# A change to a kernel

A Trainium2 kernel in raw Bass. Each change is traced through the code before it is run; then its result is given, and at the end why.

## The inputs

From the reference program:

~~~python
kernel_name = 'mk_adj_ffn_d2_adj_r2_054f98'
~~~

The reference program's inputs, by name, type and shape:

~~~text
x: float32 [64, 128, 128]
adj: int32 [64, 128, 128]
L0_gnn_W: float32 [128, 128]
L0_gnn_a: float32 [256]
L0_ffn_router_w1: float32 [128, 64]
L0_ffn_router_b1: float32 [64]
L0_ffn_router_w2: float32 [64, 6]
L0_ffn_router_b2: float32 [6]
L0_ffn_expert_w1: float32 [6, 128, 128]
L0_ffn_expert_b1: float32 [6, 128]
L0_ffn_expert_w2: float32 [6, 128, 128]
L0_ffn_expert_b2: float32 [6, 128]
L0_ffn_expert_w3: float32 [6, 128, 128]
L0_ffn_expert_b3: float32 [6, 128]
L1_gnn_W: float32 [128, 128]
L1_gnn_a: float32 [256, 1]
L1_ffn_Wr: float32 [128, 8]
L1_ffn_br: float32 [8]
L1_ffn_W1: float32 [8, 128, 256]
L1_ffn_b1: float32 [8, 256]
L1_ffn_W2: float32 [8, 256, 128]
L1_ffn_b2: float32 [8, 128]
L1_ffn_gamma: float32 [128]
L1_ffn_beta: float32 [128]
~~~

## The kernel

This version passes the check below. Parts that the changes do not touch are left out, as marked.

~~~python
import concourse.bass as bass
from concourse import mybir
F32 = mybir.dt.float32
F32R = mybir.dt.float32r
BF16 = mybir.dt.bfloat16
I32 = mybir.dt.int32
U32 = mybir.dt.uint32
ALU = mybir.AluOpType
ACT = mybir.ActivationFunctionType
AX = mybir.AxisListType.X
P = 128
NG = 64
GG = 4
N = NG // GG
GW = GG * P
E0 = 6
RH = 64
# ... lines 18 to 33 left out
LEAD = {"norm0": 3, "attn0": 2, "route": 1, "experts": 0, "attn1": -1, "pool": -2}
# ... lines 35 to 45 left out
def norm_stage(nc, name):
# ... lines 47 to 59 left out
    st["xn_ready"] = nc.alloc_semaphore(name + "_xn_ready")
# ... lines 61 to 71 left out
def norm_root(st, p, eps, minus_half, g, rstd_used):
    p.wait_ge(st["var_ready"], g + 1)
    p.tensor_tensor(st["vare"][:, :], st["mv"][:, :, 1], eps[:, :], ALU.add).then_inc(st["vare_ready"], 1)
    p.wait_ge(st["vare_ready"], g + 1)
    need(p, rstd_used, g)
    p.tensor_tensor(st["rstd"][:, :], st["vare"][:, :], minus_half[:, :], ALU.pow).then_inc(st["rstd_ready"], 1)
# ... lines 78 to 83 left out
def norm_apply_act(st, a, dst, src, g):
    a.wait_ge(st["shift_step"], 2 * g + 2)
    for t in range(GG):
        last = a.activation(dst(t), src(t), ACT.Identity, bias=st["shift"][:, t:t + 1],
                            scale=st["rstd"][:, t:t + 1])
    last.then_inc(st["xn_ready"], 1)
def norm_apply(st, v, dst, src, g):
# ... lines 91 to 94 left out
    last.then_inc(st["xn_ready"], 1)
def attn_stage(nc, name, bank, parts):
# ... lines 97 to 99 left out
    def sem(what):
        return nc.alloc_semaphore(name + "_" + what)
# ... lines 102 to 140 left out
    st["x_ready"] = sem("x_ready")
# ... lines 142 to 186 left out
def attn_act_rows(st, a, g):
    a.wait_ge(st["rows_done"], g + 1)
    need(a, st["z_done"], g)
    a.activation(st["rows"][:, :], st["bank"].bitcast(BF16)[:, 0:P], ACT.Copy).then_inc(st["rows_ready"], 1)
def attn_act_z(st, a, g):
    a.wait_ge(st["z_done"], g + 1)
    need(a, st["x_ready"], g)
    a.activation(st["lk"][:, :], st["bank"][:, :], ACT.Copy).then_inc(st["z_ready"], 1)
def attn_act_exp(st, a, g):
# ... lines 196 to 198 left out
    for t in range(GG):
        s = slice(t * P, (t + 1) * P)
        last = a.activation(st["pr"][:, s], st["lk"][:, s], ACT.Exp, bias=st["nm"][:, t:t + 1])
    last.then_inc(st["pr_ready"], 1)
def attn_act_prT(st, a, g):
    a.wait_ge(st["prT_done"], g + 1)
    need(a, st["x_ready"], g)
    a.activation(st["prT"][:, :], st["bank"][:, :], ACT.Copy).then_inc(st["prT_ready"], 1)
def attn_act_elu(st, a, g):
# ... lines 208 to 210 left out
    a.activation(st["lk"][:, :], st["lk"][:, :], ACT.Relu, bias=1.0, scale=-1.0).then_inc(st["yneg_ready"], 1)
# ... lines 212 to 237 left out
def attn_dve_negative(st, v, x, const_ready, g):
# ... lines 239 to 241 left out
    v.tensor_tensor(x[:, cols(g)], st["prT"][:, :], st["lk"][:, :], ALU.subtract).then_inc(st["x_ready"], 1)
# ... lines 243 to 252 left out
def attn_pool_negative(st, p, x, const_ready, g):
# ... lines 254 to 257 left out
    p.tensor_tensor(x[:, cols(g)], st["prT"][:, :], st["lk"][:, :], ALU.subtract).then_inc(st["x_ready"], 1)
def build(nc, A, out):
    def sb(name, shape, dt=F32):
        return nc.alloc_sbuf_tensor(name, shape, dt)
    def sem(name):
        return nc.alloc_semaphore(name)
    bank = [nc.alloc_psum_tensor("bank%d" % b, [P, GW], F32)[:, :] for b in range(4)]
    wide = nc.alloc_psum_tensor("wide", [P, 4 * GW], F32)
    bank += [wide[:, b * GW:(b + 1) * GW] for b in range(4)]
    b_h2, b_h1, b_out, b_pool, b_at0, b_parts, b_at1, b_misc = bank
# ... lines 268 to 272 left out
    late_z = [b_h2[:, lane[0]], b_out[:, lane[1]]]
    late_parts = [b_at0[:, 0:2 * STRIDE].rearrange("p (t c) -> p t c", t=2),
                  b_misc[:, 0:2 * STRIDE].rearrange("p (t c) -> p t c", t=2)]
# ... lines 276 to 285 left out
    minus_half = sb("minus_half", [P, GG])
    minus_one = sb("minus_one", [P, GG])
    eps = sb("eps", [P, GG])
# ... lines 289 to 292 left out
    at0 = attn_stage(nc, "at0", b_at0, at0_parts)
    at1 = attn_stage(nc, "at1", b_at1, at1_parts)
    rn = norm_stage(nc, "route")
# ... lines 296 to 298 left out
    xnTh = sb("xnTh", [P, 2, GW], F32R)
    xnTl = sb("xnTl", [P, 2, GW], F32R)
    rw1h = sb("rw1h", [P, RH], F32R)
    rw1l = sb("rw1l", [P, RH], F32R)
    rb1 = sb("rb1", [RH, 1])
    rh = sb("rh", [RH + 1, GW])
    rw2 = sb("rw2", [RH + 1, E0])
# ... lines 306 to 309 left out
    w2 = sb("w2", [P, E0, P])
    w3 = sb("w3", [P, E0, P])
    b1 = sb("b1", [P, E0])
    b2 = sb("b2", [P, E0])
# ... lines 314 to 361 left out
    hid = [at0["lk"], at0["pr"], p_xn, w2[:, 0:GG, :].rearrange("p a d -> p (a d)")]
# ... lines 363 to 371 left out
    small_loaded = sem("small_loaded")
# ... lines 373 to 389 left out
    xnTh_ready = sem("xnTh_ready")
    xnTl_ready = sem("xnTl_ready")
    rh_done = sem("rh_done")
    rh_ready = sem("rh_ready")
# ... lines 394 to 440 left out
    def rounds(eng, body, end=N - 4):
        for i in range(-3, 3):
            body(i, i)
        with eng.Fori(3, end, 2) as i:
            body(i, 3)
            body(i + 1, 4)
        for i in range(end + 1, N + 2):
            body(i, i)
    def chosen(engine, first, count):
        return nc.values_load_multi_w_load_instructions(
            gidx[0:1, bass.ds(first * 2, 2 * count)], engines=(engine,), min_val=0, max_val=E1 - 1,
            skip_runtime_bounds_check_because="clamped to these bounds where gidx is written")[1]
    def live(stage, i0, shift=0):
        return 0 <= i0 + LEAD[stage] + shift < N
    def last(i0):
        return i0 == N - 1 - LEAD["pool"]
    def newest(i, i0, stage):
        lead = LEAD[stage] + 1
# ... lines 459 to 461 left out
    with nc.Block() as block:
        @block.sync
        def _(sp):
            xg = A["x"].rearrange("(g t) p d -> g p t d", t=GG)
            ag = A["adj"].rearrange("(g t) p d -> g p t d", t=GG)
            def load_late():
                w2d = A["L1_ffn_W2"].rearrange("e (c f) d -> f e c d", c=FC)
                for c in range(FC):
                    sp.dma_start(W2[:, :, c * P:(c + 1) * P], w2d[:, :, c, :]).then_inc(late_loaded, 16)
                with nc.allow_non_contiguous_dma(reason="bias columns, once"):
                    for c in range(FC):
                        sp.dma_start(b1col[:, c, :], A["L1_ffn_b1"][:, c * P:(c + 1) * P].rearrange("e p -> p e"))\
                            .then_inc(late_loaded, 16)
                sp.dma_start(b2e[:, :], A["L1_ffn_b2"]).then_inc(late_loaded, 16)
                sp.dma_start(wr[:, :], A["L1_ffn_Wr"]).then_inc(late_loaded, 16)
                sp.dma_start(br[:, :], A["L1_ffn_br"].partition_broadcast(NG)).then_inc(late_loaded, 16)
                sp.dma_start(gamma[:, :], A["L1_ffn_gamma"].partition_broadcast(P)).then_inc(late_loaded, 16)
                sp.dma_start(beta[:, :], A["L1_ffn_beta"].partition_broadcast(P)).then_inc(late_loaded, 16)
# ... lines 480 to 495 left out
            sp.dma_start(at0["w"][:, 0:P], A["L0_gnn_W"]).then_inc(early_loaded, 16)
            sp.dma_start(at1["w"][:, 0:P], A["L1_gnn_W"]).then_inc(early_loaded, 16)
            def weights(g, par, ahead):
                settle(sp, const_ready)
                sp.wait_ge(wrow_ready, g + 1)
                sp.dma_start(w_dram[par].rearrange("e (t p) -> (e t) p", p=P), wrow[0:KW, :]).then_inc(w_stored, 16)
                settle(sp, const_ready)
                sp.wait_ge(w_stored, 16 * g + 16)
                for e in range(E0):
                    if e == 4:
                        ahead()
                    settle(sp, const_ready)
                    need(sp, h2w_ready, (g - 1) * E0 + e + 1)
                    sp.dma_start(wide_w[:, e, :], w_dram[par, e].partition_broadcast(P)).then_inc(w_loaded[e], 16)
            load(0, -1)
            load(1, 1)
            sp.wait_ge(b3_zero, 1)
# ... lines 513 to 518 stand in the diff
                    if i0 >= 1 - LEAD["norm0"] and live("norm0", i0, 1):
                        load(i + 4, i0 % 2)
                if live("route", i0):
                    weights(i + 1, (i0 + 1) % 2, ahead)
                else:
                    ahead()
            rounds(sp, body, N - 6)
            sp.wait_ge(h2w_ready, N * E0)
            sp.dma_start(w1r, A["L1_ffn_W1"].rearrange("e d f -> d e f")).then_inc(w1_resident, 16)
            def load_w1(g, par, first=0, count=GG):
                picked = chosen(mybir.EngineType.SP, GG * g + first, count)
                for t in range(first, first + count):
                    slot = GG * par + t
                    need(sp, up_done, GG * g + t + 1 - SLOT)
                    for k in range(2):
                        sp.dma_start(w1c[:, slot, k, :], A["L1_ffn_W1"][bass.ds(picked[2 * (t - first) + k], 1)]
# ... lines 535 to 555 left out
        def _(p):
# ... lines 557 to 566 left out
            p.memset(minus_half[:, :], -0.5).then_inc(const_ready, 1)
            p.memset(eps[:, :], EPS).then_inc(const_ready, 1)
# ... lines 569 to 578 left out
                p.affine_select(out=spread[:, :, :, :].rearrange("p w t d -> p (w t) d"),
                                in_=spread[:, :, :, :].rearrange("p w t d -> p (w t) d"),
                                compare_op=ALU.not_equal, fill=1.0, base=-q,
                                pattern=[[-16, 2 * GG], [0, P]], channel_multiplier=1).then_inc(spread_step, 1)
            def later_constants():
                p.memset(level[:, :, :], JUST_BELOW).then_inc(const_step, 1)
                p.memset(tilemark[:, :, :], 0.0).then_inc(const_step, 1)
                p.memset(wgt[:, :, :], 0.0).then_inc(const_step, 1)
                p.wait_ge(const_step, 6)
                p.affine_select(out=level[:, :, :], in_=level[:, :, :], compare_op=ALU.is_gt, fill=0.0, base=0,
                                pattern=[[1, E0], [-1, E0]], channel_multiplier=0).then_inc(level_ready, 1)
                p.affine_select(out=tilemark[:, :, :], in_=tilemark[:, :, :], compare_op=ALU.not_equal, fill=1.0,
                                base=0, pattern=[[-1, GG], [-GG, P // GG]], channel_multiplier=1)\
                    .then_inc(const_step, 1)
            def expert_numbers():
# ... lines 594 to 603 stand in the diff
                    attn_pool_split(at0, p, zero, N)
                if live("attn1", i0, -1) and not last(i0):
                    attn_pool_negative(at1, p, x, const_ready, i - 2)
                if live("attn1", i0) and i0 != N:
                    attn_pool_split(at1, p, zero, i - 1)
                if last(i0):
                    norm_root(rn, p, eps, minus_half, N, rn["xn_ready"])
                    p.wait_ge(rn["rstd_ready"], N + 1)
                    p.tensor_tensor(rn["shift0"][:, :], rn["mv"][:, :, 0], rn["rstd"][:, :], ALU.mult)\
                        .then_inc(rn["shift_step"], 1)
                    p.wait_ge(rn["shift_step"], 1)
                    p.tensor_tensor(rn["shift"][:, :], rn["shift0"][:, :], minus_one[:, :], ALU.mult)\
                        .then_inc(rn["shift_step"], 1)
                    p.tensor_copy(rstd3[:, (N - 1) * GG:N * GG], rn["rstd"][:, :])
                elif live("pool", i0):
                    g = i - 2
                    norm_root(pn, p, eps, minus_half, g, pn["xn_ready"])
                    norm_shift(pn, p, minus_one, g)
                    p.tensor_copy(rstd3[:, bass.ds(g * GG, GG)], pn["rstd"][:, :])
                if live("norm0", i0):
                    norm_root(at0["norm"], p, eps, minus_half, i + 3, at0["wh_ready"])
                if live("route", i0, 1) and i0 != -LEAD["route"]:
                    norm_root(rn, p, eps, minus_half, i + 2, rn["xn_ready"])
                if i0 == -LEAD["norm0"]:
                    later_constants()
                if i0 == 1 - LEAD["norm0"]:
# ... lines 630 to 633 left out
            def group(g, g0, par):
                if g0 > 1:
                    finish(g - 2, par)
                if g0 > 0:
                    norm_root(fn, p, eps, minus_half, g - 1, fn["xn_ready"])
# ... lines 639 to 642 left out
            def finish(g, par):
                p.wait_ge(fn["xn_ready"], g + 1)
# ... lines 645 to 650 left out
                group(g, 4, 0)
                group(g + 1, 5, 1)
            finish(N - 2, 0)
            norm_root(fn, p, eps, minus_half, N - 1, fn["xn_ready"])
        @block.scalar
        def _(a):
            with nc.allow_non_contiguous_dma(reason="bias columns, once"):
                a.dma_start(at0["a"][:, :], A["L0_gnn_a"].rearrange("(t p) -> p t", p=P)).then_inc(early_loaded, 16)
                a.dma_start(at1["a"][:, :], A["L1_gnn_a"].rearrange("(t p) a -> p (t a)", p=P))\
                    .then_inc(early_loaded, 16)
                a.dma_start(rb1[:, :], A["L0_ffn_router_b1"].unsqueeze(1)).then_inc(small_loaded, 16)
                a.dma_start(rw2[0:RH, :], A["L0_ffn_router_w2"]).then_inc(small_loaded, 16)
                a.dma_start(rw2[RH:RH + 1, :], A["L0_ffn_router_b2"].unsqueeze(0)).then_inc(small_loaded, 16)
                a.dma_start(b1[:, :], A["L0_ffn_expert_b1"].rearrange("e p -> p e")).then_inc(small_loaded, 16)
# ... lines 665 to 675 stand in the diff
                a.wait_ge(l2_done, n + 1)
                need(a, h2w_ready, n - 1)
                a.activation(h2[:, e % 2, :], b_h2[:, :], ACT.Relu, bias=b2[:, e:e + 1]).then_inc(h2_ready, 1)
            def relu1(n, e):
                a.wait_ge(l1_done, n + 1)
                a.activation(h1[:, e % 2, :], b_h1[:, :], ACT.Relu, bias=b1[:, e:e + 1]).then_inc(h1_ready, 1)
            def x_tile(g):
                return lambda t: x[:, bass.ds(g * GW + t * P, P)]
            def buf_tile(buf):
                return lambda t: buf[:, t * P:(t + 1) * P]
            def pooled(g):
                a.wait_ge(p_xnT_done, g + 1)
                for t in range(GG):
                    m = bass.ds(g * GG + t, 1)
# ... lines 690 to 692 left out
            def late_attention():
# ... lines 694 to 698 left out
                a.activation(at0["rows"][:, :], b_out.bitcast(BF16)[:, 0:P], ACT.Copy).then_inc(at0["rows_ready"], 1)
                for q in range(2):
                    a.wait_ge(at0["z_done"], N + 1 + q)
                    need(a, at0["x_ready"], N)
                    a.activation(at0["lk"][:, lane[q]], late_z[q], ACT.Copy).then_inc(at0["z_ready"], 1)
                for q in range(2):
                    a.wait_ge(at0["lk_ready"], N + 1 + q)
                    a.wait_ge(at0["nm_ready"], N + 1 + q)
                    for t in range(2 * q, 2 * q + 2):
                        c = slice(t * P, (t + 1) * P)
                        last_t = a.activation(at0["pr"][:, c], at0["lk"][:, c], ACT.Exp, bias=at0["nm"][:, t:t + 1])
# ... lines 710 to 713 left out
                for q in range(2):
# ... lines 715 to 717 left out
                    a.activation(at0["lk"][:, lane[q]], at0["lk"][:, lane[q]], ACT.Relu, bias=1.0, scale=-1.0)\
                        .then_inc(at0["yneg_ready"], 1)
            def body(i, i0):
                if i0 == N:
                    late_attention()
                if i0 >= N:
                    return
                run = live("experts", i0)
                if i0 == -LEAD["route"]:
                    a.wait_ge(small_loaded, SMALL)
                    a.wait_ge(split_step, 5)
                attn0, attn1, route, pool = (live(k, i0) for k in ("attn0", "attn1", "route", "pool"))
                n = i * E0
                if run and i0 > 0:
                    relu2(n, 0)
                if live("attn1", i0, -1):
# ... lines 734 to 749 stand in the diff
                    attn_act_elu(at1, a, i - 2)
                if attn0:
                    attn_act_z(at0, a, i + 2)
                def route_relu(g):
                    a.wait_ge(rh_done, g + 1)
                    need(a, lg_done, g)
# ... lines 756 to 773 stand in the diff
                    a.wait_ge(route_step, ROUTE * (i + 1) + 2)
                    a.activation(pe0[:, :, :], lgd[:, :, :], ACT.Exp).then_inc(pe0_ready, 1)
                if i0 == -LEAD["route"]:
                    route_exp()
# ... lines 778 to 784 stand in the diff
                    route_exp()
                if attn1:
                    attn_act_rows(at1, a, i - 1)
                if route:
                    a.wait_ge(route_step, ROUTE * (i + 1) + 5)
                    a.activation(pq[:, :, :], pd[:, :, :], ACT.Exp).then_inc(pq_ready, 1)
                if pool:
                    need(a, p_xnT_done, i - 2)
                    norm_apply_act(pn, a, buf_tile(p_xn), x_tile(i - 2), i - 2)
                if run:
                    relu2(n + 4, 4)
# ... lines 796 to 802 stand in the diff
                    relu1(n + 5, 5)
                if attn1:
                    attn_act_z(at1, a, i - 1)
                if pool:
                    pooled(i - 2)
                if live("attn0", i0, 1):
                    attn_act_xT(at0, a, i + 3)
# ... lines 810 to 815 stand in the diff
                if attn1:
                    attn_act_exp(at1, a, i - 1)
                if route:
                    g = i + 1
                    a.wait_ge(wrow_ready, g + 1)
                    need(a, l2_done, (g - 1) * E0 + 3)
                    a.activation(wrows[:, :], wrow[:, :], ACT.Copy).then_inc(wrow_high, 1)
                if i0 == -LEAD["route"]:
                    relu2(1, 1)
            rounds(a, body)
            a.wait_ge(msum_done, 2)
            a.activation(msum[:, NG - 2 * GG:NG], b_pool[:, 0:2 * GG], ACT.Copy).then_inc(msum_ready, 1)
            a.wait_ge(head_dve, 2)
            a.activation(hd[:, 3, :], hd[:, 0, :], ACT.Exp, bias=hd[:, 2, 0:1]).then_inc(head_act, 1)
# ... lines 830 to 839 left out
            def gelus(m, t, experts):
                a.wait_ge(up_done, m + 1)
                need(a, down_done, m - 3)
                for j in range(2 * FC):
                    k, c = j // FC, j % FC
                    s = slice(j * P, (j + 1) * P)
                    last = a.activation(hid[t][:, s], up_bank[t][:, s], ACT.Gelu,
                                        bias=b1col[:, c, bass.ds(experts[k], 1)])
# ... lines 848 to 854 left out
            def group(g, g0, par):
                picked = chosen(mybir.EngineType.Activation, GG * g, GG)
                if g0 == 0:
# ... lines 858 to 862 left out
                    a.activation(hd[:, 10, 2:4], eps[0:NG, 0:2], ACT.Gelu)
# ... lines 864 to 885 left out
        def _(v):
# ... lines 887 to 895 left out
            def split_w1():
                v.wait_ge(raw_loaded, RAW)
                v.memset(rh[RH:RH + 1, :], 1.0).then_inc(split_step, 1)
                raw = h1[:, :, :].rearrange("p a f -> p (a f)")[:, 0:E0 * P]
                v.tensor_copy(w1h[:, :], raw).then_inc(split_step, 1)
                v.tensor_copy(rw1h[:, :], h2[:, 0, 0:RH]).then_inc(split_step, 1)
                v.wait_ge(split_step, 3)
                v.tensor_tensor(w1l[:, :], raw, w1h[:, :].bitcast(F32), ALU.subtract).then_inc(split_step, 1)
                v.tensor_tensor(rw1l[:, :], h2[:, 0, 0:RH], rw1h[:, :].bitcast(F32), ALU.subtract)\
                    .then_inc(split_step, 1)
            def split_b3():
                v.wait_ge(small_loaded, SMALL)
                v.wait_ge(const_step, 7)
                v.wait_ge(level_ready, 1)
                v.tensor_reduce(rowtile[:, :], tilemark[:, :, :], AX, ALU.max).then_inc(split_step, 1)
                v.tensor_copy(b3h[:, :], b3[:, :]).then_inc(split_step, 1)
# ... lines 912 to 918 stand in the diff
            def x_tile(g):
                return lambda t: x[:, bass.ds(g * GW + t * P, P)]
            def buf_tile(buf):
                return lambda t: buf[:, t * P:(t + 1) * P]
            def make_mask(g, par):
                v.wait_ge(adj_loaded, 16 * g + 16)
                v.tensor_scalar(mask[:, cols(g)], adj_in[:, par, :], 0.0, MASKED, ALU.is_le, ALU.mult)\
                    .then_inc(mask_ready, 1)
            def weigh(n, g, e):
                v.wait_ge(h2_ready, n + 1)
                v.wait_ge(w_loaded[e], 16 * g + 16)
                need(v, l3_done, n - 1)
                v.tensor_tensor(h2w[:, e % 2, :], h2[:, e % 2, :], wide_w[:, e, :], ALU.mult).then_inc(h2w_ready, 1)
            def route_first(g):
                base = ROUTE * g
                v.wait_ge(lg_done, g + 1)
                lg = b_misc[:, 0:GG * E0].rearrange("p (t e) -> p t e", t=GG)
# ... lines 936 to 980 left out
            def weight_rows(g):
# ... lines 982 to 985 left out
                v.tensor_copy(wrow[:, :], b_misc[0:KB, 0:P]).then_inc(wrow_ready, 1)
            def weight_low(g):
                v.wait_ge(wrow_high, g + 1)
                low = slice(32, 32 + KW)
                v.tensor_tensor(wrows[low, :], wrow[low, :], wrows[low, :].bitcast(F32), ALU.subtract)\
                    .then_inc(wrow_low, 1)
            def measure(st, g, source_ready, value, src=None):
                settle(v, const_ready)
                v.wait_ge(source_ready, value)
                need(v, st["var_ready"], g)
                norm_measure(st, v, src or x_tile(g), g, st["xn_ready"] if st in (rn, pn) else st["rstd_ready"])
            def late_attention():
                v.wait_ge(l3_done, N * E0)
                v.wait_ge(at1["x_ready"], N - 2)
                v.tensor_tensor(xe[:, 1 - N % 2, :], b_out[:, :], x[:, cols(N - 1)], ALU.add).then_inc(x_experts_ready, 1)
                measure(at1["norm"], N - 1, x_experts_ready, N, lambda t: xe[:, 1 - N % 2, t * P:(t + 1) * P])
# ... lines 1002 to 1018 left out
                measure(pn, N - 2, at1["x_ready"], N - 1)
# ... lines 1020 to 1031 left out
                for q in range(2):
                    xh = slice((N - 1) * GW + 2 * q * P, (N - 1) * GW + 2 * (q + 1) * P)
                    v.wait_ge(at0["elu_ready"], N + 1 + q)
                    v.wait_ge(at0["yneg_ready"], N + 1 + q)
                    v.tensor_tensor(x[:, xh], at0["prT"][:, lane[q]], at0["lk"][:, lane[q]], ALU.subtract)\
                        .then_inc(at0["x_ready"], 1)
                measure(rn, N, at0["x_ready"], N + 2, x_tile(N - 1))
                v.wait_ge(r_xnT_done, N)
                norm_apply(pn, v, buf_tile(r_xn), x_tile(N - 2), N - 2)
                v.wait_ge(p_xnT_done, N - 2)
                norm_apply(rn, v, buf_tile(p_xn), x_tile(N - 1), N)
            def body(i, i0):
                if i0 == N:
                    late_attention()
                if i0 >= N:
                    return
# ... lines 1048 to 1065 stand in the diff
                    v.wait_ge(l3_done, i * E0)
                    need(v, at1["x_ready"], i - 2)
                    v.tensor_tensor(xe[:, (i0 + 1) % 2, :], b_out[:, :], x[:, cols(i - 1)], ALU.add)\
                        .then_inc(x_experts_ready, 1)
                if live("attn1", i0, -1):
                    attn_dve_y(at1, v, i - 2)
                if attn1:
                    measure(at1["norm"], i - 1, x_experts_ready, i, lambda t: xe[:, (i0 + 1) % 2, t * P:(t + 1) * P])
                def route_low(g, par):
                    v.wait_ge(xnTh_ready, g + 1)
                    v.tensor_tensor(xnTl[:, par, :], b_misc[:, :], xnTh[:, par, :].bitcast(F32),
                                    ALU.subtract).then_inc(xnTl_ready, 1)
                if run and i0 > 0:
                    weigh(n, i, 0)
                if route and i0 != 0:
                    route_low(i + 1, (i0 + 1) % 2)
                if run and i0 > 0:
# ... lines 1083 to 1095 stand in the diff
                if live("norm0", i0) and i0 != -LEAD["route"]:
                    make_mask(i + 3, (i0 + 1) % 2)
                if i0 == -LEAD["attn0"]:
                    split_b3()
                if pool:
# ... lines 1101 to 1113 stand in the diff
                if i0 == -LEAD["route"]:
                    measure(at0["norm"], 2, x_loaded, 16 * 3)
                    make_mask(2, 0)
                if attn0:
                    attn_dve_positive(at0, v, x[:, cols(i + 2)], const_ready, i + 2)
                    attn_dve_negative(at0, v, x, const_ready, i + 2)
                if run:
                    weigh(n + 4, i, 4)
                if attn1:
                    attn_dve_max(at1, v, i - 1)
                if live("route", i0, 1) and i0 != -LEAD["route"]:
                    measure(rn, i + 2, at0["x_ready"], i + 3)
                if route and i0 != -LEAD["route"]:
                    weight_rows(i + 1)
                if run:
                    weigh(n + 5, i, 5)
# ... lines 1130 to 1139 left out
            step(v.scalar_tensor_tensor(h(0), b_misc[0:NG, 0:E1], 1.0 / P, br[:, :], ALU.mult, ALU.add))
# ... lines 1141 to 1148 left out
            step(v.reciprocal(h(5), b_misc[0:NG, 0:E1]))
# ... lines 1150 to 1160 left out
            v.tensor_scalar(gidx[0:1, 0:2 * NG].rearrange("p (m k) -> p k m", k=2),
                            b_misc[0:1, 0:2 * NG].rearrange("p (k m) -> p k m", k=2),
# ... lines 1163 to 1175 left out
            v.tensor_copy(gatesT[:, :], b_misc[0:E1, GW // 2:GW // 2 + NG]).then_inc(bmix_step, 1)
# ... lines 1177 to 1179 left out
            v.tensor_copy(bmix[:, :], b_misc[0:NG, GW // 2 + NG:GW // 2 + NG + P]).then_inc(bmix_step, 1)
            def tail_sum(g, par):
# ... lines 1182 to 1198 left out
                norm_measure(fn, v, buf_tile(sm[par]), g, fn["xn_ready"])
# ... lines 1200 to 1275 left out
        def _(pe):
# ... lines 1277 to 1280 left out
            def busy_fill(i0, count):
                if -LEAD["attn0"] <= i0 < 0:
                    busy(b_pool, count)
# ... lines 1284 to 1297 left out
            def layer1(n, g, par, e):
                ws = slice(e * P, (e + 1) * P)
                pe.matmul(b_h1[:, :], w1h[:, ws], xnTh[:, par, :], start=True, stop=False)
                pe.matmul(b_h1[:, :], w1l[:, ws], xnTh[:, par, :], start=False, stop=False)
                pe.matmul(b_h1[:, :], w1h[:, ws], xnTl[:, par, :], start=False, stop=True)\
                    .then_inc(l1_done, 1)
            def layer2(n, e):
                pe.wait_ge(h1_ready, n + 1)
                need(pe, h2_ready, n)
                pe.matmul(b_h2[:, :], w2[:, e, :], h1[:, e % 2, :], start=True, stop=True).then_inc(l2_done, 1)
            def bias3(g):
                pe.wait_ge(wrow_low, g + 1)
                need(pe, x_experts_ready, g)
                pe.matmul(b_out[:, :], wrows[:, :], b3x[:, :, :].rearrange("p t d -> p (t d)"), start=True, stop=False,
                          skip_group_check=True)
            def layer3(n, e):
                pe.wait_ge(h2w_ready, n + 1)
                for t in range(GG):
                    s = slice(t * P, (t + 1) * P)
                    last = pe.matmul(b_out[:, s], h2w[:, e % 2, s], w3[:, e, :], start=False,
                                     stop=(e == E0 - 1), skip_group_check=True)
                last.then_inc(l3_done, 1)
            def weights_transpose(g):
                pe.wait_ge(route_step, ROUTE * (g + 1))
                pe.transpose(b_misc[0:KB, 0:P], wgt[:, :, :].rearrange("p r c -> p (r c)")[:, 0:KB], ident[:, :])\
                    .then_inc(wrow_done, 1)
            def route_transpose(i, i0):
                pe.wait_ge(rn["xn_ready"], i + 2)
                need(pe, wrow_ready, i + 1)
                for t in range(GG):
# ... lines 1328 to 1338 stand in the diff
                pe.wait_ge(rh_ready, g + 1)
                for t in range(GG):
                    last = pe.matmul(b_misc[:, t * E0:(t + 1) * E0], rh[:, t * P:(t + 1) * P], rw2[:, :],
                                     start=True, stop=True)
                last.then_inc(lg_done, 1)
            def pool_transpose(i, i0):
                g = i - 2
                pe.wait_ge(pn["xn_ready"], g + 1)
                need(pe, xnT3_ready, g)
                for t in range(GG):
                    q = slice(t * P, (t + 1) * P)
                    last = pe.transpose(b_pool[:, q], p_xn[:, q], ident[:, :])
                last.then_inc(p_xnT_done, 1)
            def late_attention():
                layer3(N * E0 - 1, E0 - 1)
# ... lines 1354 to 1368 left out
                pe.transpose(b_out.bitcast(BF16)[:, 0:P], at0["src"][:, :], identb[:, :]).then_inc(at0["rows_done"], 1)
# ... lines 1370 to 1399 left out
                pool_sums(rn, N - 1, N + 1, 2, GG)
# ... lines 1401 to 1408 left out
            def body(i, i0):
# ... lines 1410 to 1413 left out
                run = live("experts", i0)
                attn0, attn1, route, pool = (live(k, i0) for k in ("attn0", "attn1", "route", "pool"))
                par = i0 % 2
                n = i * E0
                if i0 == -LEAD["attn0"]:
                    pe.wait_ge(spread_step, 6)
                    pe.wait_ge(ones_ready, 2)
                if i0 == -LEAD["route"]:
                    pe.wait_ge(small_loaded, SMALL)
                    pe.wait_ge(split_step, 5)
                if i0 == 0:
                    pe.wait_ge(split_step, 12)
                if run and i0 > 0:
                    layer2(n, 0)
                if live("attn1", i0, -1):
# ... lines 1429 to 1439 stand in the diff
                if attn0:
# ... lines 1441 to 1497 stand in the diff
                    attn_pe_scores(at1, pe, identb, mask, spread, i - 1)
                if run:
                    layer3(n + 3, 3)
                if pool:
                    pool_transpose(i, i0)
                if i0 == -LEAD["route"]:
                    layer2(0, 0)
                    weights_transpose(0)
                    layer1(1, 0, 1 - par, 1)
                if live("attn0", i0, 1):
                    busy_fill(i0, 5 if i0 < -LEAD["route"] else 0)
                    if i0 == -LEAD["norm0"]:
                        pe.wait_ge(wc_ready, 1)
                        attn_pe_transpose_x(at0, pe, ident, x, 0, x_loaded, 16)
# ... lines 1512 to 1514 left out
                    busy_fill(i0, 3 if i0 < -LEAD["route"] else 0)
                if route and i0 != -LEAD["route"]:
                    weights_transpose(i + 1)
                if run:
                    layer2(n + 5, 5)
                if live("experts", i0, 1) and run:
                    pe.wait_ge(xnTl_ready, i + 2)
                    layer1(n + 6, i + 1, 1 - par, 0)
                if run:
                    layer3(n + 4, 4)
                if live("attn0", i0, 1):
                    need(pe, at0["y_ready"], newest(i, i0, "attn0"))
                    attn_pe_project(at0, pe, i + 3)
                if i0 == -LEAD["route"]:
                    layer2(1, 1)
            rounds(pe, body)
            pe.wait_ge(late_loaded, LATE)
            def last_transposes(st, normed, src, bank):
                pe.wait_ge(st["xn_ready"], normed)
# ... lines 1534 to 1539 left out
            pe.matmul(b_misc[0:NG, 0:E1], msum[:, :], wr[:, :], start=True, stop=True).then_inc(head_pe, 1)
            last_transposes(rn, N + 1, p_xn, b_at0)
            pe.wait_ge(head_dve, 5)
            pe.matmul(b_misc[0:NG, 0:E1], ones[0:NG, 0:NG], hd[:, 4, :], start=True, stop=True)\
# ... lines 1544 to 1546 left out
            for k in range(2):
                last_t = pe.matmul(b_misc[0:1, k * NG:(k + 1) * NG], pairs[:, 2 + k:3 + k], ident[0:NG, 0:NG],
# ... lines 1549 to 1553 left out
            def gates_rows():
                pe.wait_ge(bmix_step, E1 + 1)
                pe.matmul(b_misc[0:E1, GW // 2:GW // 2 + NG], gates[:, 0, :], ident[0:NG, 0:NG], start=True,
# ... lines 1557 to 1560 left out
            def bias_rows():
                pe.wait_ge(bmix_step, E1 + 2)
                pe.matmul(b_misc[0:NG, GW // 2 + NG:GW // 2 + NG + P], gatesT[:, :], b2e[:, :], start=True, stop=True,
# ... lines 1564 to 1611 left out
_INS = ["x", "adj", "L0_gnn_W", "L0_gnn_a", "L0_ffn_router_w1", "L0_ffn_router_b1", "L0_ffn_router_w2",
        "L0_ffn_router_b2", "L0_ffn_expert_w1", "L0_ffn_expert_b1", "L0_ffn_expert_w2", "L0_ffn_expert_b2",
        "L0_ffn_expert_w3", "L0_ffn_expert_b3", "L1_gnn_W", "L1_gnn_a", "L1_ffn_Wr", "L1_ffn_br",
# ... lines 1615 to 1629 left out
~~~

## The check

Each version is built for the chip and then run in the instruction-level simulator with its race detector on. The run must end, and the outputs must be finite and agree with the reference within bounds. A version can fail by a data race, a semaphore race, a deadlock, NaN or inf, wrong values, a read of memory that it has not written, or a refusal by the build. The simulator fills memory that was never written with NaN and refuses most reads of bytes that still belong to an earlier tile.

## Change 1, to the kernel above

~~~diff
--- before.py
+++ after.py
@@ -513,6 +513,10 @@
             for q in range(3):
                 sp.dma_start(b3[32 * q:32 * q + KW, :],
                              A["L0_ffn_expert_b3"].unsqueeze(1).broadcast_to([E0, GG, P])).then_inc(small_loaded, 16)
+            with nc.allow_non_contiguous_dma(reason="bias columns, once"):
+                sp.dma_start(b2[:, :], A["L0_ffn_expert_b2"].rearrange("e p -> p e")).then_inc(small_loaded, 16)
+            sp.dma_start(w2[:, :, :], A["L0_ffn_expert_w2"].rearrange("e d h -> d e h")).then_inc(small_loaded, 16)
+            sp.dma_start(w3[:, :, :], A["L0_ffn_expert_w3"].rearrange("e d h -> d e h")).then_inc(small_loaded, 16)
             load_late()
             def body(i, i0):
                 def ahead():
@@ -594,10 +598,10 @@
                 for e in range(E1):
                     p.memset(expert[:, e:e + 1], float(e)).then_inc(bmix_step, 1)
             def body(i, i0):
+                if i0 == 0:
+                    norm_root(rn, p, eps, minus_half, 1, rn["xn_ready"])
                 if live("attn0", i0):
                     attn_pool_split(at0, p, zero, i + 2)
-                if i0 == 0:
-                    norm_root(rn, p, eps, minus_half, 1, rn["xn_ready"])
                 if live("attn1", i0):
                     norm_root(at1["norm"], p, eps, minus_half, i - 1, at1["wh_ready"])
                 if i0 == N:
@@ -665,11 +669,6 @@
                 a.dma_start(h2[:, 0, 0:RH], A["L0_ffn_router_w1"]).then_inc(raw_loaded, 16)
                 a.dma_start(h1[:, :, :].rearrange("p a f -> p (a f)")[:, 0:E0 * P],
                             A["L0_ffn_expert_w1"].rearrange("e d h -> d e h")).then_inc(raw_loaded, 16)
-                a.dma_start(b2[:, :], A["L0_ffn_expert_b2"].rearrange("e p -> p e")).then_inc(small_loaded, 16)
-                a.dma_start(w2[:, :, :], A["L0_ffn_expert_w2"].rearrange("e d h -> d e h"))\
-                    .then_inc(small_loaded, 16)
-                a.dma_start(w3[:, :, :], A["L0_ffn_expert_w3"].rearrange("e d h -> d e h"))\
-                    .then_inc(small_loaded, 16)
             a.wait_ge(const_ready, 5)
             a.activation(at0["nm"][:, :], eps[:, :], ACT.Copy)
             def relu2(n, e):
@@ -734,16 +733,22 @@
                     attn_act_prT(at1, a, i - 2)
                 if run and i0 > 0:
                     relu1(n + 1, 1)
-                if attn0:
-                    attn_act_rows(at0, a, i + 2)
-                if i0 == 0:
-                    relu1(2, 2)
                 def route_high(g, par):
                     a.wait_ge(r_xnT_done, g + 1)
                     need(a, l1_done, (g - 1) * E0)
                     a.activation(xnTh[:, par, :], b_misc[:, :], ACT.Copy).then_inc(xnTh_ready, 1)
-                if route and i0 != 0:
+                if i0 == 0:
+                    relu1(2, 2)
+                    relu2(2, 2)
+                if i0 == -LEAD["route"]:
+                    route_high(0, 0)
+                if attn0:
+                    attn_act_rows(at0, a, i + 2)
+                if route and i0 > 0:
                     route_high(i + 1, (i0 + 1) % 2)
+                if i0 == 0:
+                    route_high(1, 1)
+                    relu1(3, 3)
                 if run and i0 > 0:
                     relu2(n + 1, 1)
                 if live("attn1", i0, -1):
@@ -756,18 +761,17 @@
                     a.activation(rh[0:RH, :], b_misc[0:RH, :], ACT.Relu, bias=rb1[:, :]).then_inc(rh_ready, 1)
                 if run and i0 > 0:
                     relu1(n + 2, 2)
-                if i0 == 0:
-                    route_high(1, 1)
                 if attn1:
                     attn_act_xT(at1, a, i - 1)
-                if run:
+                if run and i0 > 0:
                     relu2(n + 2, 2)
-                if route and i0 != 0:
+                if route:
                     route_relu(i + 1)
-                if run:
+                if run and i0 > 0:
                     relu1(n + 3, 3)
                 if i0 == 0:
-                    route_relu(1)
+                    relu2(3, 3)
+                    relu1(4, 4)
                 if attn0:
                     attn_act_exp(at0, a, i + 2)
                 def route_exp():
@@ -778,7 +782,7 @@
                     relu1(0, 0)
                 if attn0:
                     attn_act_prT(at0, a, i + 2)
-                if run:
+                if run and i0 > 0:
                     relu2(n + 3, 3)
                     relu1(n + 4, 4)
                 if route and i0 != -LEAD["route"]:
@@ -796,7 +800,6 @@
                 if i0 == -LEAD["route"]:
                     a.wait_ge(wrow_done, 1)
                     a.activation(wrow[:, :], b_misc[0:KB, 0:P], ACT.Copy).then_inc(wrow_ready, 1)
-                    relu2(0, 0)
                 if attn0:
                     attn_act_elu(at0, a, i + 2)
                 if run:
@@ -810,6 +813,7 @@
                 if run:
                     relu2(n + 5, 5)
                 if i0 == -LEAD["route"]:
+                    relu2(0, 0)
                     relu1(1, 1)
                 elif live("experts", i0, 1):
                     relu1(n + 6, 0)
@@ -912,7 +916,9 @@
                 v.wait_ge(split_step, 7)
                 v.tensor_tensor(b3l[:, :], b3[:, :], b3h[:, :].bitcast(F32), ALU.subtract).then_inc(split_step, 1)
                 v.wait_ge(split_step, 8)
-                for t in range(GG):
+                place_b3(0, 2)
+            def place_b3(first, end):
+                for t in range(first, end):
                     v.tensor_scalar(b3x[0:64, t, :], b3h[0:64, :].bitcast(F32), rowtile[0:64, t:t + 1], None, ALU.mult)
                     v.tensor_scalar(b3x[64:KB, t, :], b3l[64:KB, :], rowtile[64:KB, t:t + 1], None, ALU.mult)\
                         .then_inc(split_step, 1)
@@ -1048,18 +1054,21 @@
                 run = live("experts", i0)
                 n = i * E0
                 attn0, attn1, route, pool = (live(k, i0) for k in ("attn0", "attn1", "route", "pool"))
+                if i0 == 0:
+                    measure(rn, 1, at0["x_ready"], 2)
+                    weight_low(0)
                 if attn0:
                     attn_dve_wh(at0, v, i + 2)
                 if i0 == -LEAD["attn0"]:
                     split_w1()
                 if i0 == 0:
-                    measure(rn, 1, at0["x_ready"], 2)
-                    weight_low(0)
                     weigh(0, 0, 0)
                     weigh(1, 0, 1)
                 if route:
                     need(v, r_xnT_done, i + 1)
                     norm_apply(rn, v, buf_tile(r_xn), x_tile(i + 1), i + 1)
+                if i0 == -LEAD["route"]:
+                    place_b3(2, GG)
                 if live("route", i0, -1) and i0 != 0:
                     weight_low(i)
                 if live("experts", i0, -1):
@@ -1083,13 +1092,14 @@
                     weigh(n + 1, i, 1)
                 if i0 == 0:
                     route_low(1, 1)
+                    weigh(2, 0, 2)
                 if live("attn1", i0, -1):
                     attn_dve_positive(at1, v, xe[:, i0 % 2, :], const_ready, i - 2)
                 if attn0:
                     attn_dve_max(at0, v, i + 2)
                 if live("norm0", i0) and i0 != -LEAD["route"]:
                     measure(at0["norm"], i + 3, x_loaded, 16 * (i + 3) + 16)
-                if run:
+                if run and i0 > 0:
                     weigh(n + 2, i, 2)
                 if attn1:
                     attn_dve_wh(at1, v, i - 1)
@@ -1101,13 +1111,15 @@
                     measure(pn, i - 2, at1["x_ready"], i - 1)
                 if route:
                     route_first(i + 1)
+                if i0 == 0:
+                    weigh(3, 0, 3)
                 if route:
                     route_rank(i + 1)
                 if i0 == -LEAD["route"]:
                     route_weights(0)
                 if attn0:
                     attn_dve_y(at0, v, i + 2)
-                if run:
+                if run and i0 > 0:
                     weigh(n + 3, i, 3)
                 if route and i0 != -LEAD["route"]:
                     route_weights(i + 1)
@@ -1328,11 +1340,12 @@
                     q = slice(t * P, (t + 1) * P)
                     last = pe.transpose(b_misc[:, q], r_xn[:, q], ident[:, :])
                 last.then_inc(r_xnT_done, 1)
-            def route_hidden(g, par):
+            def route_hidden_high(g, par):
                 pe.wait_ge(xnTh_ready, g + 1)
-                pe.wait_ge(xnTl_ready, g + 1)
                 pe.matmul(b_misc[0:RH, :], rw1h[:, :], xnTh[:, par, :], start=True, stop=False)
                 pe.matmul(b_misc[0:RH, :], rw1l[:, :], xnTh[:, par, :], start=False, stop=False)
+            def route_hidden_low(g, par):
+                pe.wait_ge(xnTl_ready, g + 1)
                 pe.matmul(b_misc[0:RH, :], rw1h[:, :], xnTl[:, par, :], start=False, stop=True)\
                     .then_inc(rh_done, 1)
             def route_logits(g):
@@ -1429,11 +1442,13 @@
                     attn_pe_transpose_probs(at1, pe, ident, i - 2)
                 if live("experts", i0, -1):
                     layer3(n - 1, E0 - 1)
-                if run:
-                    if i0 == 0:
-                        layer1(n + 2, i, par, 2)
-                    else:
-                        layer1(n + 1, i, par, 1)
+                if i0 == 0:
+                    layer1(2, 0, 0, 2)
+                    bias3(0)
+                    layer3(0, 0)
+                    layer2(2, 2)
+                elif run:
+                    layer1(n + 1, i, par, 1)
                 if live("attn1", i0, -1):
                     need(pe, at0["wh_ready"], newest(i, i0, "attn0"))
                     attn_pe_aggregate(at1, pe, i - 2)
@@ -1441,57 +1456,68 @@
                     if i0 == -LEAD["attn0"]:
                         pe.wait_ge(spread_step, 6)
                     busy_fill(i0, 12)
+                    if i0 == -LEAD["route"]:
+                        route_transpose(i, i0)
                     attn_pe_rows(at0, pe, identb, i + 2)
-                    busy_fill(i0, 3)
-                if route and i0 != 0:
+                    busy_fill(i0, 3 if i0 == -LEAD["attn0"] else 0)
+                if route and i0 >= 0:
                     route_transpose(i, i0)
+                if i0 == -LEAD["route"]:
+                    route_hidden_high(0, 0)
+                if i0 == 0:
+                    layer1(3, 0, 0, 3)
+                    layer3(1, 1)
                 if run and i0 > 0:
                     layer2(n + 1, 1)
                 if attn0:
                     pe.wait_ge(mask_ready, i + 3)
                     attn_pe_scores(at0, pe, identb, mask, spread, i + 2)
-                if run:
-                    if i0 > 0:
-                        layer1(n + 2, i, par, 2)
+                if run and i0 > 0:
+                    layer1(n + 2, i, par, 2)
                     bias3(i)
                 if attn1:
                     attn_pe_transpose_x(at1, pe, ident, xe[:, (i0 + 1) % 2, :], i - 1, x_experts_ready, i)
-                if i0 == 0:
-                    route_transpose(0, 0)
-                if run:
+                if run and i0 > 0:
                     layer3(n, 0)
-                if route and i0 != 0:
-                    busy_fill(i0, 3)
-                    route_hidden(i + 1, 1 - par)
-                    if i0 == -LEAD["route"]:
-                        layer1(0, 0, 1 - par, 0)
-                if run:
+                if route and i0 >= 0:
+                    route_hidden_high(i + 1, 1 - par)
+                if route:
+                    route_hidden_low(i + 1, 1 - par)
+                if i0 == -LEAD["route"]:
+                    layer1(0, 0, 1 - par, 0)
+                if run and i0 > 0:
                     layer2(n + 2, 2)
                     layer1(n + 3, i, par, 3)
                 if i0 == 0:
-                    route_hidden(1, 1)
+                    layer2(3, 3)
+                    layer1(4, 0, 0, 4)
                 if attn1:
                     need(pe, at1["y_ready"], newest(i - 1, i0 - 1, "attn1"))
                     attn_pe_project(at1, pe, i - 1)
-                if run:
+                if run and i0 > 0:
                     layer3(n + 1, 1)
                 if route:
                     route_logits(i + 1)
+                if i0 == 0:
+                    layer3(2, 2)
+                    layer2(4, 4)
                 if attn0:
                     busy_fill(i0, 16 if i0 == -LEAD["attn0"] else 0)
                     attn_pe_transpose_probs(at0, pe, ident, i + 2)
                     busy_fill(i0, 3)
-                if run:
+                if run and i0 > 0:
                     layer2(n + 3, 3)
                     layer1(n + 4, i, par, 4)
+                if i0 == 0:
+                    layer1(5, 0, 0, 5)
                 if attn1:
                     attn_pe_rows(at1, pe, identb, i - 1)
-                if run:
+                if run and i0 > 0:
                     layer3(n + 2, 2)
                 if attn0:
                     need(pe, at1["wh_ready"], newest(i, i0, "attn1"))
                     attn_pe_aggregate(at0, pe, i + 2)
-                if run:
+                if run and i0 > 0:
                     layer2(n + 4, 4)
                     layer1(n + 5, i, par, 5)
                 if attn1:
~~~

### Trace

1. The diff, in its order.
- sync: `b2`, `w2`, `w3` loads enter the SP queue before `load_late()`, each adding 16 to `small_loaded`.
- Pool: at `i0 == 0`, `norm_root(rn, ..., 1, ...)` moves ahead of `attn_pool_split(at0, ...)`.
- scalar: the three loads are removed. At `i0 == 0` the `relu1`/`relu2` calls for 2 and 3, `relu1` for 4 and `route_high(1, 1)` change place. At `i0 == -1`, `route_high(0, 0)` goes before `attn_act_rows`, and `relu2(0, 0)` goes to just before `relu1(1, 1)`.
- vector: `split_b3` calls `place_b3(0, 2)`, and `place_b3(2, GG)` follows at `i0 == -1`. `measure(rn, 1, ...)` and `weight_low(0)` move up; `weigh(2, 0, 2)` and `weigh(3, 0, 3)` change place.
- tensor: `route_hidden` becomes `route_hidden_high` (waits `xnTh_ready`) and `route_hidden_low` (waits `xnTl_ready`), both on `b_misc[0:RH, :]`. The order of `layer1/2/3`, `bias3` and `route_transpose` changes at -1 and 0.

2. Are the moved loads still counted? Three increments of 16 leave ACT and three enter SP, on the same semaphore. SP waits for `b3_zero`, not for ACT. PE, ACT and DVE wait `small_loaded, SMALL`, the full total, so completion order among the DMAs does not matter. Closed.

3. Does the split of `split_b3` keep the count? At round -2, `split_step` reaches 8 after the `b3l` subtract. `place_b3(0, 2)` adds 2 and `place_b3(2, 4)` adds 2, giving 12. PE has `pe.wait_ge(split_step, 12)` at `i0 == 0`, before `bias3(0)`. The second half reads `b3h`, `b3l` and `rowtile`, produced before the waits for 7 and 8. No printed wait for 9 to 12 precedes the second half. Closed by that wait for 12.

4. Does the early Pool `norm_root(rn, 1)` stall? It waits for `var_ready`, from DVE's `measure(rn, 1, at0["x_ready"], 2)`. The measure is now the first DVE call of round 0 and needs `x_ready` 2, produced in round -1 by `attn_dve_negative(at0, ..., 1)`. The ACT inputs to that also lie in round -1. No ring is seen.

5. Experts at round 0, issue orders:
- PE: `layer1(2)`, `bias3(0)`, `layer3(0)`, `layer2(2)`, rows, `route_transpose(0, 0)`, `layer1(3)`, `layer3(1)`, scores, hidden high and low, `layer2(3)`, `layer1(4)`, logits, `layer3(2)`, `layer2(4)`, probabilities, `layer1(5)`.
- ACT: `relu1(2)`, `relu2(2)`, rows, `route_high(1)`, `relu1(3)`, z, `route_relu(1)`, `relu2(3)`, `relu1(4)`.
- DVE: measure, `weight_low(0)`, wh, `weigh(0)`, `weigh(1)`, `norm_apply`, `route_low(1)`, `weigh(2)`, and `weigh(3)` after `route_first`.
`bias3(0)` waits `wrow_low` 1. DVE supplies it early, after ACT's `wrow_high` at the end of round -1. `layer3(0)` waits `h2w_ready` 1, and `weigh(0)` needs only `h2_ready` 1. `layer2(2)` waits `h1_ready` 3, supplied by `relu1(2)`. `relu2(2)` needs `l2_done` 3 and `h2w_ready` 1. No ring arises there.

6. Buffers in the same stretch. `layer1(3)` overwrites `b_h1`, which `relu1(2)` reads; `layer2(2)` has already waited `h1_ready` 3. `layer1(4)` follows `layer2(3)`, which waited 4, and `layer1(5)` follows `layer2(4)`, which waited 5. `relu1(4)` overwrites `h1[:, 0, :]`, read by `layer2(2)`; ACT's `relu2(2)` waited `l2_done` 3. `layer2(4)` overwrites `b_h2` after `need(pe, h2_ready, n)` with n = 4. These close.

7. `b_misc` between the route stages is the next item. At `i0 == -1`, g = 0:
- PE: `route_transpose` fills all of `b_misc` and raises `r_xnT_done` to 1.
- ACT: `a.wait_ge(r_xnT_done, g + 1)`, copies `b_misc` to `xnTh`, raises `xnTh_ready` to 1.
- DVE: `v.wait_ge(xnTh_ready, g + 1)`, then `v.tensor_tensor(xnTl[:, par, :], b_misc[:, :], xnTh[:, par, :].bitcast(F32), ALU.subtract)`, which raises `xnTl_ready` to 1.
- PE: previously waited for both `xnTh_ready` and `xnTl_ready` before its first hidden matmul.
In the changed code, `route_hidden_high` waits only `pe.wait_ge(xnTh_ready, g + 1)` and then issues `pe.matmul(b_misc[0:RH, :], rw1h[:, :], xnTh[:, par, :], start=True, stop=False)`. The `xnTl_ready` wait comes two matmuls later.

8. Can something else order DVE's read before this write? PE runs `route_transpose`, `attn_pe_rows(at0, 1)`, `busy_fill(i0, 0)`, `route_hidden_high(0, 0)`. Any wait inside the unprinted rows body comes before the hidden matmul. DVE cannot start `route_low(0, 0)` until `xnTh_ready` is 1, and ACT raises that in `route_high(0, 0)`, now its first listed action of the round, before `attn_act_rows`. A rows wait on DVE work preceding `route_low` would prove nothing about `route_low`. From `xnTh_ready` 1, both the DVE read of rows 0 to 63 and the PE write of rows 0 to 63 are released, with no edge between them. Their bank is the same `b_misc`, 512 fp32 columns wide.

9. Does the addressing separate them? `RH = 64`, so the matmul writes partitions 0 to 63, two quadrants; the DVE reads all 128 partitions of the same bank. The Trainium skill's PSUM page says that a TensorE write and a VectorE read on one bank and quadrant at once raise a collision, and that PSUM needs guarding by semaphore. PE and DVE are separate queues, so neither's own order helps. The `xnTl_ready` wait in `route_hidden_low` protects only the third matmul. The suspicion stands.

10. Other rounds. At `i0 == 0`, `route_hidden_high(1, 1)` follows `layer3(1, 1)` and the scores. `layer3(1, 1)` needs `h2w_ready` 2, from `weigh(1, 0, 1)`, which precedes `route_low(1, 1)` on DVE, so it does not order the read. In a middle round such as i = 5, `layer3(n, 0)` needs `weigh(n, i, 0)`, again issued before `route_low(i + 1, ...)`. The same opening recurs there, subject to unprinted attention waits. The round -1 case does not depend on them, because no PE instruction separates `route_hidden_high`'s wait from its write.

11. Does an earlier stop hide it? In round -1, `route_transpose` needs `rn["xn_ready"]` 1. Its variance and root belong to the end of round -2, and `norm_apply(rn, ..., 0)` follows `attn_dve_wh(at0, v, 1)`, whose projection PE issued in round -2. Moving the transpose ahead of `attn_pe_rows` therefore makes no visible ring. `relu2(0, 0)` now follows `attn_act_elu(at0, 1)` and `attn_act_xT(at0, 2)`. PE's `layer2(0, 0)` and `layer1(1, ...)` precede PE's transpose of x for group 2, and neither waits on `relu2(0, 0)`: `need(pe, h2_ready, 0)` is trivial and `layer1(1)` has no wait. No deadlock is found before the conflict.

12. Weighing: the unordered pair in step 8 exists on every schedule, in the first route round. If the write lands early, `xnTl` would also be wrong, but the race detector sees the missing order first. The other moved calls show no printed ring or lost count. The forecast is a data race on `b_misc`, between `route_hidden_high`'s matmul and `route_low`'s subtract.

Verdict before the run: it fails with a data race (chance of passing: 3 in 100).

### Result

The version failed with a data race.

~~~text
PsumBankConflict: PSUM bank conflict (core 0): PE WRITE(wide) and the earlier DVE READ(wide) both use PSUM bank 7, partitions 0-31, and nothing orders them: the earlier instruction is DVE instruction #64 and engine PE is only synchronized with DVE instructions through #59.
Prior Instruction I-3338 : DVE TensorTensor wait:S[xnTh_ready]>=1 out=[dt.float32r@xnTl_set:[[1024, 128], [1, 512]]] in=[dt.float32@wide_set+1536:[[2048, 128], [1, 512]], dt.float32@xnTh_set:[[1024, 128], [1, 512]]] op=AluOpType.subtract  update:S[xnTl_ready]++1
Current Instruction I-5506 :  PE Matmult wait:S[xnTh_ready]>=1 out=[dt.float32@wide_set+1536:[[2048, 64], [1, 512]]] in=[dt.float32r@xnTh_set:[[1024, 128], [1, 512]], dt.float32r@rw1h_set:[[64, 128], [1, 64]]] start_tensor_calc=True stop_tensor_calc=False tile_size=(128, 64) tile_position=(0, 0) 
~~~

## Trying a fix

Step 8 found this: PE I-5506, the first matmul of `route_hidden_high(0, 0)`, writes `b_misc` (bank 7, `wide` offset 1536) after waiting only `xnTh_ready`. I-3338, DVE #64, is `route_low`'s subtract; PE is synchronized only through #59. Step 10's later rounds share the opening.

~~~diff
--- before.py
+++ after.py
@@ -1343,8 +1343,8 @@
             def route_hidden_high(g, par):
                 pe.wait_ge(xnTh_ready, g + 1)
+                pe.wait_ge(xnTl_ready, g + 1)
                 pe.matmul(b_misc[0:RH, :], rw1h[:, :], xnTh[:, par, :], start=True, stop=False)
                 pe.matmul(b_misc[0:RH, :], rw1l[:, :], xnTh[:, par, :], start=False, stop=False)
             def route_hidden_low(g, par):
-                pe.wait_ge(xnTl_ready, g + 1)
                 pe.matmul(b_misc[0:RH, :], rw1h[:, :], xnTl[:, par, :], start=False, stop=True)\
                     .then_inc(rh_done, 1)
~~~

Waiting `xnTl_ready` before the first hidden matmul orders every write of that group after the subtract, in all rounds. The low matmul stays covered by queue order. In round -1 `route_low(0, 0)` precedes `attn_dve_max`, and in round 0 `route_low(1, 1)` needs only `weigh` calls whose inputs come earlier, so no printed ring closes. The remaining risk is a second fault in the reordered round 0 or in unprinted attention waits. Chance of passing: 84 in 100.

The patched version passed the check.

The pass confirms that the restored wait closes the race, and the check finds no second fault; the patched version was not run on a chip. The patch cures the fault and gives up the overlap of the high matmuls with `route_low`. In round -1 the scores now wait for that subtract too. The forecast's "needs only `weigh` calls" is false: `route_low(1, 1)` also waits for `xnTh_ready` 2, which ACT's `route_high(1, 1)` raises.

## Why change 1 failed

In the earlier kernel `pe.wait_ge(xnTl_ready, g + 1)` stood ahead of these same matmuls and protected the read. The deciding rule, in the Trainium skill's PSUM page and in the message, is that two engines' accesses to one bank and quadrant must be ordered. A chip can be harmed as well: the page reports a collision error and wrong reads when they overlap, and an early write would replace the data from which `xnTl` is formed.

The trace in hindsight. The forecast made before the first run was right. Steps 7 to 9 decided it. One sentence of step 5 is false: `weigh(0)` does not need only `h2_ready` 1, since it also has `v.wait_ge(w_loaded[e], 16 * g + 16)`, fed by SP's `weights` of round -1. The patched version keeps that wait and ran to its end, so the slip did not touch the forecast. Step 7 says that the `xnTl_ready` wait comes two matmuls later; in round -1, which it describes, `attn_pe_scores(at0, ...)` also stands between `route_hidden_high(0, 0)` and that wait, which leaves the missing order as it is. The reason that step 10 gives for round -1 is also too weak, since a PE wait ahead of the one on `xnTh_ready` could have ordered the subtract. Step 8 set aside the unprinted rows body, and the result confirms that nothing in it ordered the subtract. Step 10 left later rounds subject to unprinted attention waits; no run shows a conflict there, and the patched version puts the wait ahead of their matmuls too. Steps 4, 5 and 11 closed ring doubts partly on unprinted attention bodies. The patched version keeps those reorderings of experts and normalization and ran to its end, so they hold in the simulator.

To carry over. When a PE stage that overwrites a PSUM bank is split so that part can start earlier, check that every other engine's earlier accesses to the quadrants of that bank that the stage writes are still ordered before its first matmul, not only before the matmul that consumes the derived operand.
